# A change to a kernel

A Trainium2 kernel in raw Bass. Each change is traced through the code before it is run; then its result is given, and at the end why.

## The inputs

The reference program's inputs, by name, type and shape:

~~~text
x: float32 [2, 1024, 256]
cond_1024: float32 [2, 256]
L0_cond_w_q: float32 [256, 256]
L0_cond_b_q: float32 [256]
L0_cond_w_k: float32 [256, 256]
L0_cond_b_k: float32 [256]
L0_cond_w_v: float32 [256, 256]
L0_cond_b_v: float32 [256]
L0_cond_w_o: float32 [256, 256]
L0_cond_b_o: float32 [256]
L0_cond_w_f1: float32 [256, 1024]
L0_cond_b_f1: float32 [1024]
L0_cond_w_f2: float32 [1024, 256]
L0_cond_b_f2: float32 [256]
L0_cond_w_ada: float32 [256, 1536]
L0_cond_b_ada: float32 [1536]
~~~

## The kernel

This version passes the check below. Parts that the changes do not touch are left out, as marked.

~~~python
import math
from contextlib import ExitStack
import numpy as np
import concourse.bass as bass
from concourse import mybir
F32 = mybir.dt.float32
F16 = mybir.dt.float16
I32 = mybir.dt.int32
ALU = mybir.AluOpType
ACT = mybir.ActivationFunctionType
AX_X = mybir.AxisListType.X
P = 128
B, S, D, H, FF = 2, 1024, 256, 16, 1024
HD = D // H
KD = D // P
KF = FF // P
TILES = B * S // P
TB = TILES // B
CH = 2
HG = 4
RING = 3
QW = 512
GROUPS = B * (S // QW) * (H // HG)
KT = S // P
KTU = 2
UNITS = GROUPS * KT * KTU
UT = QW // P
LAYER_UNITS = TILES // UT
EPS = 1e-7
EPS2 = EPS * EPS
MAX_TANH = float(np.float32(1.0 - 1e-5))
A = math.atanh(MAX_TANH)
def _beta(a, b):
    return math.exp(math.lgamma(a) + math.lgamma(b) - math.lgamma(a + b))
C = _beta(HD / 2, 0.5) / _beta(D / 2, 0.5)
assert C * C > H and A * A / math.sqrt(HD) < 60
SH1, SC1, G1, SH2, SC2, G2 = range(6)
def _atanh_series():
    w = (0.5 - 0.5 * np.cos(np.pi * (np.arange(2000) + 0.5) / 2000)) / 9
    fit = np.polynomial.chebyshev.Chebyshev.fit(w, np.arctanh(np.sqrt(w)) / np.sqrt(w), 4)
    return [float(c) for c in fit.convert(kind=np.polynomial.Polynomial).coef]
ATANH = _atanh_series()
def group(g):
    n = H // HG
    return g // (2 * n), g // n % 2, g % n
def key_tile_order():
    first = [(g, kt) for part in (range(0, 4), range(4, 6), range(6, KT)) for g in range(2) for kt in part]
    return first + [(g, kt) for g in range(2, GROUPS) for kt in range(KT)]
ORDER = key_tile_order()
LAST = [ORDER.index((g, KT - 1)) for g in range(GROUPS)]
STAGES = [(g, *part) for part in ((0, 4), (4, 6), (6, KT)) for g in range(2)] + \
    [(g, 0, KT) for g in range(2, GROUPS)]
def timeline():
    fill = {}
    def put(unit, *jobs):
        for job in jobs:
            fill.setdefault(int(unit), []).append(job)
    out = [("ada", 0), ("ada_add", 0)] + [("ada", i) for i in range(1, 5)] + [("x_rstd", 0), ("u_all", 0)]
    out += [("uT", 0), ("za", 0), ("zv", 0), ("zb", 0)] + [("foldT", i) for i in range(4)] + [("ada", 5)]
    out += [("ada_add", i) for i in range(1, 5)]
    out += [("uT", 1), ("split", 0), ("ada_add", 5), ("parts", 0), ("za", 1), ("zv", 1), ("zb", 1), ("split", 1)]
    out += [("qkT", 0), ("qkT", 1), ("foldF", 0), ("uT", 2), ("parts", 1), ("za", 2), ("zv", 2), ("zb", 2)]
    out += [("foldF", 1), ("qkT", 2), ("qkT", 3), ("foldB", 0)]
    out += [("stage", 0), ("stage", 1), ("sums_zero", 0)]
    put(0, ("split", 2))
    put(4, ("parts", 2))
    put(6, ("uT", 3))
    put(7, ("za", 3))
    put(8, ("zv", 3))
    put(9, ("zb", 3))
    put(10, ("qkT", 4))
    put(11, ("qkT", 5), ("stage", 2), ("stage", 3))
    put(12, ("split", 3))
    put(14, ("parts", 3))
    put(21, ("qkT", 6))
    put(22, ("qkT", 7), ("stage", 4), ("stage", 5))
    put(23, ("x_stats", 1))
    put(25, ("x_norm", 1))
    put(29, ("x_rstd", 1))
    for c, n in zip(range(TB // CH, TILES // CH), PROJ_AT):
        for kind, later in PROJ_STEPS:
            put(n + later, (kind, c))
        put(n + QKT_STEPS[0], ("qkT", 2 * c))
        put(n + QKT_STEPS[1], ("qkT", 2 * c + 1))
    def layers(v, n, d):
        for kind, later in LAYER_STEPS:
            m = {"oT": 2, "y": 2, "u2T": 2, "ff": UT}.get(kind, 1)
            for i in range(m):
                put(n + (later + i * (2 if kind == "ff" else 1)) * d, (kind, m * v + i))
    for v, n in enumerate(LAYERS_AT):
        layers(v, n, LAYERS_PACE)
    layers(LAYER_UNITS - 1, UNITS + 8, 1)
    for n in range(UNITS):
        out.append(("exp", n))
        if n % KTU == KTU - 1 and n >= 2 * KTU - 1:
            out.append(("sums", n // KTU - 1))
        for g in range(GROUPS):
            if n == KTU * LAST[g] + 5:
                out.append(("acc", g))
            if n == KTU * LAST[g] + 8:
                out.append(("accT", g))
            if g >= 2 and n == KTU * LAST[g - 2] + 4:
                out.append(("stage", STAGES.index((g, 0, KT))))
        out += fill.pop(n, [])
    out += [("sums", UNITS // KTU - 1), ("acc", GROUPS - 1), ("accT", GROUPS - 1)]
    for n in sorted(fill):
        out += fill[n]
    return out
PROJ_AT = (31, 54, 77, 100)
PROJ_STEPS = (("u", 0), ("u_sq", 2), ("uT", 4), ("za", 6), ("zv", 8), ("zb", 9), ("split", 11), ("parts", 14))
QKT_STEPS = (20, 22)
LAYER_STEPS = (("oT", 0), ("y", 2), ("gy", 4), ("mid", 7), ("mid_tanh", 9), ("x1", 10), ("x1_norm", 14),
               ("x1_rstd", 18), ("u2", 21), ("u2_norm", 24), ("u2T", 24), ("ff", 26), ("end", 33), ("end_y", 36),
               ("end_norm", 39), ("end_tanh", 42))
LAYERS_AT = (74, 138, 202)
LAYERS_PACE = 1.2
TIMELINE = timeline()
SCORES, SUMS = 2, 6
def bank_of(kind, n):
    early = n < 2 if kind == "zb" else n < 4
    return {
        "ada": lambda: {0: SUMS, 5: SUMS + 1}.get(n, SCORES + n - 1), "uT": lambda: 0, "za": lambda: 1, "zv": lambda: 0,
        "zb": lambda: SUMS + 1 if early else 1, "foldT": lambda: SUMS, "foldF": lambda: SUMS,
        "foldB": lambda: SUMS, "qT": lambda: SCORES + 2 * (n % 2) if early else 0,
        "kT": lambda: SCORES + 1 + 2 * (n % 2) if early else 1, "accT": lambda: n % 2,
        "oT": lambda: n % 2, "y": lambda: n % 2, "u2T": lambda: n % 2, "ff": lambda: n % 2,
    }[kind]()
TOKEN_STEPS = ("x_rstd", "u_all", "u_sq", "x1_rstd", "mid", "mid_tanh", "u2_norm", "end", "end_norm", "end_tanh")
def uses_of_banks():
    at, count = {}, [0] * 8
    for kind, n in TIMELINE:
        keys = {"qkT": ("kT", "qT")}.get(kind, (kind,))
        if kind in ("ada", "uT", "za", "zv", "zb", "foldT", "foldF", "foldB", "qkT", "accT", "oT", "y", "u2T", "ff"):
            for key in keys:
                bank = bank_of(key, n)
                at[key, n] = (bank, count[bank])
                count[bank] += 1
    return at, count
BANK_USE, BANK_USES = uses_of_banks()
def build(nc, x, cond_t, w_ada, b_ada, w_qkv, b_qkv, w_o, b_o, w_f1, b_f1, b_f1_cols, w_f2, b_f2, out):
    with ExitStack() as ctx:
        def sb(name, shape, dt=F32):
            return ctx.enter_context(nc.sbuf_tensor(name, shape, dt))
        def sem(name):
            return ctx.enter_context(nc.semaphore(name))
# ... lines 146 to 164 left out
        lay = sb("lay", [P, 2, UT, D])
        small = sb("small", [P, 696])
        u_two = proj[:, 0:512].rearrange("p (t d) -> p t d", t=CH)
        uT = proj[:, 512:1024].rearrange("p (t k m) -> p t k m", t=CH, k=KD)
        z = proj[:, 1024:2560].rearrange("p (t n) -> p t n", t=CH)
        sq = proj[:, 2560:4096].rearrange("p (t n) -> p t n", t=CH)
        q_parts = proj[:, 2560:3584].bitcast(F16).rearrange("p (h s e) -> p h s e", s=4, e=HD)
        k_parts = proj[:, 3584:4608].bitcast(F16).rearrange("p (h s e) -> p h s e", s=4, e=HD)
        q_used = qT[:].bitcast(F32)[:, 0, :, 0:D]
        y_sb, x1 = q_used[:, 0:UT], q_used[:, UT:2 * UT]
        u2 = lay[:, 0]
        tT = lay[:, 1].rearrange("p t (k m) -> p t k m", k=KD)
        gz = lay[:, 1]
        pr = probs[:].rearrange("p r h q -> p (r h q)")
        w2w1 = pr[:, 0:4096].rearrange("p (f n) -> p f n", f=KF)
# ... lines 180 to 188 left out
        def u_of(c):
            return u_batch[:, CH * c:CH * (c + 1)] if CH * c < TB else u_two
        at = [0]
        def cols(n):
            at[0] += n
            return small[:, at[0] - n:at[0]]
        stats = cols(2 * TILES).rearrange("p (t s) -> p t s", s=2)
        x_n2, x_rstd, b1_n2 = cols(TILES), cols(TILES), cols(1)
        cols(1)
        cond_sb = cols(KD * B).rearrange("p (k b) -> p k b", k=KD)
# ... lines 199 to 205 left out
        s12, rs12, ts12 = cols(2 * UT), cols(2 * UT), cols(2 * UT)
        s1, s2, r_, r_s2 = s12[:, 0:UT], s12[:, UT:], rs12[:, 0:UT], rs12[:, UT:]
        s3, n_, al, y2, p_, a_, b_, t_, n2_1, rstd1, r2, usq2, d1, d2, r1 = (cols(UT) for _ in range(15))
        tanh_in, tanh_out, clip2_t = cols(UT), cols(UT), cols(UT)
        st1 = cols(2 * UT).rearrange("p (t s) -> p t s", s=2)
        wk_ps = ctx.enter_context(nc.psum_tensor("wk_ps", [P, 2, 512], F32))
        sc_ps = ctx.enter_context(nc.psum_tensor("sc_ps", [P, 2, 2, QW], F32))
        acc_ps = ctx.enter_context(nc.psum_tensor("acc_ps", [P, 2, QW], F32))
# ... lines 214 to 233 left out
        acc_ready = sem("acc_ready")
        gy_ready = sem("gy_ready")
        ysq_ready = sem("ysq_ready")
        u2_ready, u2sq_ready = sem("u2_ready"), sem("u2sq_ready")
        norm_ready, tanh_ready = sem("norm_ready"), sem("tanh_ready")
        out_ready, stored = sem("out_ready"), sem("stored")
        b1sq_ready = sem("b1sq_ready")
        logs_ready = sem("logs_ready")
# ... lines 242 to 245 left out
        ab_ready = sem("ab_ready")
        r2_ready, r1_ready = sem("r2_ready"), sem("r1_ready")
        dve_chain, pool_chain, act_chain = sem("dve_chain"), sem("pool_chain"), sem("act_chain")
        block = ctx.enter_context(nc.Block())
        def full(eng, key, n):
            bank, use = BANK_USE[key, n]
            eng.wait_ge(bank_full[bank], use + 1)
            return banks[bank], bank_free[bank]
        def drained(eng, key, n):
            bank, use = BANK_USE[key, n]
            eng.wait_ge(bank_free[bank], use + 1)
        def kz_sem(stage):
            return kz_ready[stage if stage < 6 else STAGES[stage][0] % 2]
        def on_pool(kind, n):
            return (kind in ("x_rstd", "u_sq") and n > 0
                    or kind in TOKEN_STEPS and kind not in ("x_rstd", "u_all", "u_sq") and n < LAYER_UNITS - 1)
        def token_step(work, kind, n):
            eng, mark, link, ts, mul, add = work.eng, work.mark, work.link, work.ts, work.mul, work.add
            def mobius_norm():
                link(ts(s12, s12, EPS2, ALU.max))
                work.rsqrt(rs12, s12, ts12)
                mark(ts(r_, r_, A, ALU.mult, 1.0, ALU.min))
                link(mul(n_, s2, r_s2))
                mul(tanh_in, n_, r_).then_inc(norm_ready, 1)
            def mobius_factors(x2, tanhs):
                mark(ts(b_, x2, -1.0, ALU.mult, 1.0, ALU.add))
                mark(ts(p_, s3, 2.0, ALU.mult))
                eng.wait_ge(tanh_ready, tanhs)
                link(mul(al, tanh_out, r_s2))
                mark(mul(y2, al, al))
                mark(mul(p_, p_, al))
                link(mul(b_, b_, al))
                mark(mul(y2, y2, s2))
                link(ts(p_, p_, 1.0, ALU.add))
                mark(add(a_, p_, y2))
                link(mul(t_, x2, y2))
                link(add(t_, t_, p_))
                ts(t_, t_, EPS, ALU.max).then_inc(ab_ready, 1)
            if kind in ("x_rstd", "x1_rstd"):
                eng.wait_ge(logs_ready, n + 1 if kind == "x_rstd" else B + n + 1)
                st, rstd = ((stats[:, TB * n:TB * (n + 1)], x_rstd[:, TB * n:TB * (n + 1)]) if kind == "x_rstd"
                            else (st1, rstd1))
                w = st.shape[1]
                t2, s = rowt[1][:, 0:w], rowt[3][:, 0:w]
                t1, t0 = rowt[0][:, 0:w], rowt[2][:, 0:w]
                link(mul(s, s, t2))
                link(mul(t1, s, s))
                link(mul(t1, t1, st[:, :, 1]))
                link(ts(t1, t1, 1e-6, ALU.add))
                work.rsqrt(t2, t1, t0)
                mul(rstd, s, t2).then_inc(rstd_ready, 1)
            elif kind in ("u_all", "u_sq"):
                w = TB if kind == "u_all" else CH
                eng.wait_ge(usq_ready, TB if kind == "u_all" else CH * (n + 1))
                if kind == "u_sq":
                    drained(eng, "zb", n - 1)
                work.clip(ru[:, 0:w], usq[:, 0:w], clip_t[:, 0:w]).then_inc(ru_ready, 1)
            elif kind == "mid":
                eng.wait_ge(ysq_ready, 2 * n + 1)
                mobius_norm()
            elif kind == "mid_tanh":
                eng.wait_ge(dots_ready, 3 * n + 1)
                mobius_factors(x_n2[:, UT * n:UT * (n + 1)], 2 * n + 1)
            elif kind == "u2_norm":
                eng.wait_ge(u2sq_ready, n + 1)
                work.clip(r2, usq2, clip2_t).then_inc(r2_ready, 1)
            elif kind == "end":
                eng.wait_ge(r2_ready, n + 1)
                eng.wait_ge(dots_ready, 3 * n + 2)
                drained(eng, "ff", UT * n + UT - 1)
                mark(mul(d2, d2, r2))
                link(mul(clip2_t, r2, r2))
                mark(mul(d1, d1, clip2_t))
                link(ts(d2, d2, 2.0, ALU.mult))
                link(add(d1, d1, d2))
                if n == 0:
                    eng.wait_ge(b1sq_ready, 1)
                link(ts(d1, d1, b1_n2, ALU.add))
                link(work.clip(r1, d1, clip2_t))
                mul(r2, r1, r2).then_inc(r1_ready, 1)
            elif kind == "end_norm":
                eng.wait_ge(ysq_ready, 2 * n + 2)
                mobius_norm()
            elif kind == "end_tanh":
                eng.wait_ge(dots_ready, 3 * n + 3)
                mobius_factors(n2_1, 2 * n + 2)
        @block.sync
        def _(sp):
            sp.dma_start(cond_sb, cond_t).then_inc(ld_cond, 16)
            for i in range(2):
                sp.dma_start(x_sb[:, 4 * i:4 * i + 4], x[:, 4 * i:4 * i + 4]).then_inc(ld_x[i], 16)
            for i in range(3):
                sp.dma_start(ada_sb[:, :, 512 * i:512 * (i + 1)], w_ada[:, :, 512 * i:512 * (i + 1)]
                             ).then_inc(ld_ada[i], 16)
            sp.dma_start(wqkv_sb[:], w_qkv).then_inc(ld_qkv, 16)
            sp.dma_start(w1_sb, w_f1).then_inc(ld_f1, 16)
            sp.dma_start(w2w1[:, :, 0:D], w_f2).then_inc(ld_f2, 16)
# ... lines 343 to 345 left out
            for kind, n in TIMELINE:
                if kind == "stage":
                    g, t0, t1 = STAGES[n]
                    b, _, hg = group(g)
# ... lines 350 to 355 left out
                    for odd in range(2):
                        rows = slice(64 * odd, 64 * odd + 64)
                        sp.dma_start(kz[rows, g % 2, odd::2, P * t0:P * t1],
                                     kT[rows, b, 2 * hg:2 * hg + 2, P * t0:P * t1]).then_inc(kz_sem(n), 16)
                elif kind == "end_tanh":
                    sp.wait_ge(out_ready, n + 1)
                    sp.dma_start(out[:, UT * n:UT * (n + 1)], u2).then_inc(stored, 16)
            sp.wait_ge(stored, 16 * LAYER_UNITS)
        @block.gpsimd
        def _(pool):
# ... lines 366 to 376 left out
            for kind, n in TIMELINE:
                if on_pool(kind, n):
                    token_step(work, kind, n)
                elif kind == "parts":
                    pool.wait_ge(heads_ready, n + 1)
                    f = ss[:, 0:CH * 3 * H].rearrange("p (t h) -> p t h", t=CH)
# ... lines 383 to 389 left out
        def _(act):
            act.dma_start(bada_sb, b_ada.partition_broadcast(P)).then_inc(ld_bada, 16)
            act.dma_start(bqkv_sb[:], b_qkv.partition_broadcast(P)).then_inc(ld_bqkv, 16)
            act.dma_start(b1c_sb, b_f1_cols).then_inc(ld_b1c, 16)
            act.dma_start(b1_sb, b_f1.partition_broadcast(P)).then_inc(ld_b1, 16)
            act.dma_start(bo_sb[:], b_o.partition_broadcast(P)).then_inc(ld_bo, 16)
            act.dma_start(b2_sb[:], b_f2.partition_broadcast(P)).then_inc(ld_b2, 16)
            def square(a, junk, total):
                return act.activation(junk, a, ACT.Square, accum_out=total)
            def copy(o, key, n):
                bank, freed = full(act, key, n)
                if o.dtype == F16:
                    bank = bank.bitcast(F16)
                if len(o.shape) == 3:
                    bank = bank.rearrange("p (h m) -> p h m", m=o.shape[2])
                act.activation(o, bank, ACT.Copy).then_inc(freed, 1)
            chain = 0
            tanhs = 0
            for kind, n in TIMELINE:
                if kind == "u_all":
                    for t in range(TB):
                        act.wait_ge(u_ready, t + 1)
                        square(u_batch[:, t], lay[:, t // UT, t % UT], usq[:, t:t + 1]).then_inc(usq_ready, 1)
                elif kind == "u_sq":
                    act.wait_ge(u_ready, CH * (n + 1))
                    for t in range(CH):
                        square(u_two[:, t], sq[:, 0, D * t:D * (t + 1)], usq[:, t:t + 1]).then_inc(usq_ready, 1)
                elif kind == "uT" and CH * n < TB:
                    copy(uT.rearrange("p t k m -> p (t k m)"), kind, n)
                elif kind == "foldT":
                    copy(w2w1[:, 2 * n:2 * n + 2, D:2 * D], kind, n)
                elif kind == "foldF":
                    copy(fg[:, n], kind, n)
                elif kind == "foldB":
                    copy(fg_row[:], kind, n)
                    act.wait_ge(ld_b1, 16)
                    square(b1_sb, b1_sb, b1_n2).then_inc(b1sq_ready, 1)
                elif kind == "split":
                    if n:
                        full(act, "qT", CH * n - 1)
                    for t in range(CH):
                        drained(act, ("zv", "zb")[t], n)
                        act.activation(sq[:, t], z[:, t], ACT.Square).then_inc(zsq_ready, 1)
                elif kind == "qkT" and n < TB:
                    copy(kT[:, 0, :, P * n:P * (n + 1)], "kT", n)
                    copy(qT[:, 0, :, P * n:P * (n + 1)], "qT", n)
                elif kind == "exp":
                    kt = n // KTU
                    act.wait_ge(scores_ready, n + 1)
                    if n % KTU == 0 and kt >= RING:
                        act.wait_ge(sums_done, kt - RING + 1)
                    act.activation(probs[:, kt % RING, 2 * (n % 2):2 * (n % 2) + 2], sc_ps[:, n % 2],
                                   ACT.Exp, scale=1.0 / math.sqrt(HD)).then_inc(probs_ready, 1)
                elif kind == "mid":
                    act.wait_ge(gy_ready, 2 * n + 1)
                    if n:
                        act.wait_ge(stored, 16 * n)
                    for i, (a, total) in enumerate(((y_sb, s1), (x1, s2))):
                        for t in range(UT):
                            last = square(a[:, t], (u2, gz)[i][:, t], total[:, t:t + 1])
                    last.then_inc(ysq_ready, 1)
                elif kind == "u2_norm":
                    act.wait_ge(u2_ready, n + 1)
                    for t in range(UT):
                        last = square(u2[:, t], y_sb[:, t], usq2[:, t:t + 1])
                    last.then_inc(u2sq_ready, 1)
                elif kind == "end_norm":
                    act.wait_ge(gy_ready, 2 * n + 2)
                    for i, (a, total) in enumerate(((y_sb, s1), (gz, s2))):
                        for t in range(UT):
                            if i:
                                act.wait_ge(act_chain, chain - UT + 1 + t)
                            last = square(a[:, t], u2[:, t], total[:, t:t + 1])
                            if not i:
                                last.then_inc(act_chain, 1)
                                chain += 1
                    last.then_inc(ysq_ready, 1)
                elif kind in ("mid_tanh", "end_tanh"):
                    tanhs += 1
                    act.wait_ge(norm_ready, tanhs)
                    act.activation(tanh_out, tanh_in, ACT.Tanh).then_inc(tanh_ready, 1)
        @block.tensor
        def _(pe):
            def take(key, n):
                bank, use = BANK_USE[key, n]
                if use:
                    pe.wait_ge(bank_free[bank], use)
                return banks[bank], bank_full[bank]
            def product(o, lhs, rhs):
                for k in range(KD):
                    mm = pe.matmul(o, lhs(k), rhs(k), start=(k == 0), stop=(k == KD - 1))
                return mm
            def turn(bank, tiles):
                i = 0
                for tile in tiles:
                    for k in range(KD):
                        mm = pe.transpose(bank[:, P * i:P * (i + 1)], tile[:, P * k:P * (k + 1)], identf[:])
                        i += 1
                return mm
            for kind, n in TIMELINE:
                if kind == "ada":
                    if n == 0:
                        pe.wait_ge(ld_cond, 16)
# ... lines 493 to 495 left out
                    product(bank, lambda k: cond_sb[:, k, n // 3:n // 3 + 1].to_broadcast([P, P]),
                            lambda k: ada_sb[:, k, 512 * (n % 3):512 * (n % 3 + 1)]).then_inc(filled, 1)
                elif kind == "foldT":
                    if n == 0:
                        pe.wait_ge(ld_f1, 16)
# ... lines 501 to 505 left out
                    mm.then_inc(filled, 1)
                elif kind in ("foldF", "foldB"):
                    bank, filled = take(kind, n)
                    if n == 0:
                        pe.wait_ge(ld_f2, 16)
                        pe.wait_ge(ld_b1c, 16)
                    for f in range(KF):
                        lhs = (w2w1[:, f, D + P * n:D + P * (n + 1)] if kind == "foldF"
                               else b1c_sb[:, f:f + 1].to_broadcast([P, P]))
                        mm = pe.matmul(bank, lhs, w2w1[:, f], start=(f == 0), stop=(f == KF - 1))
                    mm.then_inc(filled, 1)
                elif kind == "uT":
                    bank, filled = take(kind, n)
                    pe.wait_ge(u_ready, CH * (n + 1))
                    if n == 0:
                        pe.wait_ge(consts, 4)
                    turn(bank, [u_of(n)[:, t] for t in range(CH)]).then_inc(filled, 1)
                elif kind == "za":
                    if n == 0:
                        pe.wait_ge(ld_qkv, 16)
                    drained(pe, "uT", n)
                    bank, filled = take("za", n)
                    product(bank, lambda k: uT[:, 0, k], lambda k: wqkv_sb[:, k, 0:2 * D]).then_inc(filled, 1)
                elif kind == "zv":
                    bank, filled = take("zv", n)
                    for t in range(CH):
                        mm = product(bank[:, D * t:D * (t + 1)], lambda k: uT[:, t, k],
                                     lambda k: wqkv_sb[:, k, 2 * D:3 * D])
                    mm.then_inc(filled, 1)
                elif kind == "zb":
                    bank, filled = take("zb", n)
                    product(bank, lambda k: uT[:, 1, k], lambda k: wqkv_sb[:, k, 0:2 * D]).then_inc(filled, 1)
                elif kind == "qkT":
                    pe.wait_ge(parts_ready, n // CH + 1)
# ... lines 540 to 546 left out
                elif kind == "exp":
# ... lines 548 to 552 left out
                    for i, (sg, t0, _) in enumerate(STAGES):
                        if n % KTU == 0 and (g, kt) == (sg, t0):
                            pe.wait_ge(kz_sem(i), 32 * (g // 2 + 1) if g >= 2 else 32)
                    if n >= 2:
                        pe.wait_ge(probs_ready, n - 1)
# ... lines 558 to 595 left out
                elif kind == "u2T":
                    pe.wait_ge(u2_ready, n // 2 + 1)
                    bank, filled = take(kind, n)
                    turn(bank, [u2[:, 2 * (n % 2) + t] for t in range(2)]).then_inc(filled, 1)
                elif kind == "ff":
                    if n == 0:
# ... lines 602 to 606 left out
        def _(dve):
            work = Work(dve, dve_chain)
            mark, after, link, tt, ts, stt = work.mark, work.after, work.link, work.tt, work.ts, work.stt
            def dots(a, b, o, uses):
                if uses > 1:
                    dve.wait_ge(dots_ready, uses - 1)
                done = []
                for t in range(UT):
                    if t >= 2:
                        after(done[t - 2])
                    ins = dve.tensor_tensor_reduce(dump[:, t % 2], a(t), b(t), 1.0, 0.0, ALU.mult, ALU.add,
                                                   o[:, t:t + 1])
                    if t < UT - 1:
                        done.append(mark(ins))
                ins.then_inc(dots_ready, 1)
# ... lines 622 to 643 left out
            def row_norm(st, n2, w):
                t1, t2, n, s = (t[:, 0:w] for t in rowt[0:4])
                mean, var = st[:, :, 0], st[:, :, 1]
                link(tt(t1, mean, mean, ALU.mult))
                link(tt(t1, t1, var, ALU.add))
                mark(ts(n2, t1, float(D), ALU.mult))
                link(ts(t1, t1, float(D), ALU.mult, EPS2, ALU.max))
                work.rsqrt(t2, t1, n)
                link(tt(n, t1, t2, ALU.mult))
                link(ts(n, n, MAX_TANH, ALU.min))
                atanh(s, n, w).then_inc(logs_ready, 1)
            def row_stats(st, rows, w):
                last = [mark(dve.bn_stats(bn[:, t], rows[:, t])) for t in range(w)]
                for t in range(w):
                    after(last[t])
                    last[t] = mark(dve.bn_aggr(st[:, t], bn[:, t]))
                after(last[-1])
            def modulate(o, rows, st, rstd, scale, shift, w, u_sem, each):
                first = []
                for t in range(w + 1):
                    if t < w:
                        first.append(mark(stt(o(t), rows(t), st(t), scale, ALU.subtract, ALU.mult)))
                    if t:
                        after(first[t - 1])
                        row = stt(o(t - 1), o(t - 1), rstd(t - 1), shift, ALU.mult, ALU.add)
                        if each or t == w:
                            row.then_inc(u_sem, 1)
                        else:
                            mark(row)
            def mobius_ab(uses):
                dve.wait_ge(ab_ready, uses)
                link(dve.reciprocal(t_, t_))
                mark(tt(a_, a_, t_, ALU.mult))
                link(tt(b_, b_, t_, ALU.mult))
# ... lines 678 to 684 left out
            for kind, n in TIMELINE:
# ... lines 686 to 710 left out
                elif kind == "uT" and CH * n >= TB:
                    bank, freed = full(dve, kind, n)
                    dve.tensor_copy(uT.rearrange("p t k m -> p (t k m)"), bank).then_inc(freed, 1)
                elif kind in ("za", "zv", "zb"):
                    if n == 0:
# ... lines 716 to 724 left out
                    elif kind == "zv":
                        mark(stt(z[:, 0, 2 * D:], bank[:, 0:D], ru[:, t0:t0 + 1], bqkv_sb[:, 2 * D:],
                                 ALU.mult, ALU.add))
                        stt(z[:, 1, 2 * D:], bank[:, D:2 * D], ru[:, t0 + 1:t0 + 2], bqkv_sb[:, 2 * D:],
                            ALU.mult, ALU.add).then_inc(freed, 1)
                    else:
                        stt(z[:, 1, 0:2 * D], bank, ru[:, t0 + 1:t0 + 2], bqkv_sb[:, 0:2 * D],
                            ALU.mult, ALU.add).then_inc(freed, 1)
                elif kind == "split":
                    if n:
                        dve.wait_ge(values_ready, n)
# ... lines 736 to 744 left out
                    stt(ss[:, 0:nh].rearrange("p (s h) -> p s h", h=H),
                        rn[:, 0:nh].rearrange("p (s h) -> p s h", h=H), A,
                        rn[:, nh:].unsqueeze(2).to_broadcast([P, CH * 3, H]), ALU.mult, ALU.min
                        ).then_inc(heads_ready, 1)
                elif kind == "parts":
                    dve.wait_ge(heads_ready, n + 1)
                    f = ss[:, 0:CH * 3 * H].rearrange("p (t h) -> p t h", t=CH)
# ... lines 752 to 756 left out
                    for t in range(CH):
                        after(qk[t])
                        for s, parts in ((0, q_parts), (1, k_parts)):
                            his.append(mark(dve.tensor_copy(
                                parts[:, H * t:H * (t + 1), 0],
                                z[:, t, D * s:D * (s + 1)].rearrange("p (h e) -> p h e", e=HD))))
                    los = []
                    for t in range(CH):
                        for s, parts, lo in ((0, q_parts, 2), (1, k_parts, 1)):
                            after(his[2 * t + s])
                            los.append(mark(tt(parts[:, H * t:H * (t + 1), lo],
                                               z[:, t, D * s:D * (s + 1)].rearrange("p (h e) -> p h e", e=HD),
                                               parts[:, H * t:H * (t + 1), 0], ALU.subtract)))
                    mark(dve.tensor_copy(q_parts[:, :, 1], q_parts[:, :, 0]))
                    after(los[-1])
                    mark(dve.tensor_copy(q_parts[:, :, 3], q_parts[:, :, 2]))
                    dve.tensor_copy(k_parts[:, :, 2:4], k_parts[:, :, 0:2]).then_inc(parts_ready, 1)
                elif kind == "qkT" and n >= TB:
                    for key, dst in (("kT", kT), ("qT", qT)):
                        bank, freed = full(dve, key, n)
# ... lines 777 to 781 left out
                    dve.memset(acc_ps[:], 0.0).then_inc(sums_zeroed, 1)
                elif kind == "acc":
                    dve.wait_ge(sums_done, LAST[n] + 1)
                    if n:
                        full(dve, "accT", n - 1)
                    dve.tensor_copy(accT[:], acc_ps[:, n % 2]).then_inc(acc_ready, 1)
                elif kind == "accT":
                    b, qh, hg = group(n)
                    bank, freed = full(dve, kind, n)
                    rows = bank.rearrange("p (t h e) -> p t h e", h=HG, e=32)
                    link(dve.reciprocal(rden, rows[:, :, :, HD]))
                    o = attn[b][:, UT * qh:UT * (qh + 1), HG * HD * hg:HG * HD * (hg + 1)]
                    tt(o.rearrange("p t (h e) -> p t h e", e=HD), rows[:, :, :, 0:HD],
                       rden.unsqueeze(3).to_broadcast([P, UT, HG, HD]), ALU.mult).then_inc(freed, 1)
                elif kind in ("oT", "u2T"):
                    bank, freed = full(dve, kind, n)
                    dve.tensor_copy(tT[:, 2 * (n % 2):2 * (n % 2) + 2].rearrange("p t k m -> p (t k m)"), bank
                                    ).then_inc(freed, 1)
                elif kind == "y":
                    if n == 0:
                        dve.wait_ge(ld_bo, 16)
                    bank, freed = full(dve, kind, n)
                    mark(stt(y_sb[:, 2 * (n % 2)], bank[:, 0:D], 1.0 / C, bo_sb[:], ALU.mult, ALU.add))
                    stt(y_sb[:, 2 * (n % 2) + 1], bank[:, D:], 1.0 / C, bo_sb[:], ALU.mult, ALU.add).then_inc(freed, 1)
                elif kind == "gy":
                    drained(dve, "y", 2 * n + 1)
                    b = UT * n // TB
                    tt(x1, y_sb, mods[:, b, G1].unsqueeze(1).to_broadcast([P, UT, D]), ALU.mult).then_inc(gy_ready, 1)
                    dve.wait_ge(gy_ready, 2 * n + 1)
                    dots(lambda t: x1[:, t], lambda t: x_sb[:, UT * n + t], s3, 3 * n + 1)
                elif kind == "x1":
                    mobius_ab(2 * n + 1)
                    xa = [mark(ts(y_sb[:, t], x_sb[:, UT * n + t], a_[:, t:t + 1], ALU.mult)) for t in range(UT)]
                    for t in range(UT):
                        after(xa[t])
                        xa[t] = mark(stt(x1[:, t], x1[:, t], b_[:, t:t + 1], y_sb[:, t], ALU.mult, ALU.add))
                    after(xa[-1])
                    row_stats(st1, x1, UT)
                elif kind == "x1_norm":
                    row_norm(st1, n2_1, UT)
                elif kind == "u2":
                    b = UT * n // TB
                    if n:
                        dve.wait_ge(stored, 16 * n)
                    dve.wait_ge(rstd_ready, B + n + 1)
                    modulate(lambda t: u2[:, t], lambda t: x1[:, t], lambda t: st1[:, t, 0:1],
                             lambda t: rstd1[:, t:t + 1], mods[:, b, SC2], mods[:, b, SH2], UT,
                             u2_ready, False)
                    dve.wait_ge(u2_ready, n + 1)
                    dots(lambda t: u2[:, t], lambda t: fg_row[:, D:2 * D], d2, 3 * n + 2)
                elif kind == "ff":
                    bank, freed = full(dve, kind, n)
                    t = n % UT
                    if not t:
                        dve.wait_ge(u2sq_ready, n // UT + 1)
                    mark(dve.tensor_copy(y_sb[:, t], bank[:, 0:D]))
                    dve.wait_ge(dots_ready, 3 * (n // UT) + 2)
                    dve.tensor_tensor_reduce(dump[:, 0], u2[:, t], bank[:, D:2 * D], 1.0, 0.0, ALU.mult, ALU.add,
                                             d1[:, t:t + 1]).then_inc(freed, 1)
                    drained(dve, kind, n)
                elif kind == "end_y":
                    b = UT * n // TB
                    dve.wait_ge(r1_ready, n + 1)
                    if n == 0:
                        dve.wait_ge(ld_b2, 16)
                    rows = []
                    for t in range(UT):
                        rows.append(mark(stt(gz[:, t], fg_row[:, 0:D], r1[:, t:t + 1], b2_sb[:], ALU.mult, ALU.add)))
                    for t in range(UT):
                        after(rows[t])
                        rows[t] = mark(stt(y_sb[:, t], y_sb[:, t], r2[:, t:t + 1], gz[:, t], ALU.mult, ALU.add))
                    after(rows[-1])
                    tt(gz, y_sb, mods[:, b, G2].unsqueeze(1).to_broadcast([P, UT, D]), ALU.mult).then_inc(gy_ready, 1)
                    dve.wait_ge(gy_ready, 2 * n + 2)
                    dots(lambda t: gz[:, t], lambda t: x1[:, t], s3, 3 * n + 3)
                elif kind == "end_tanh":
                    if not on_pool(kind, n):
                        token_step(work, kind, n)
                    mobius_ab(2 * n + 2)
                    xa = [mark(stt(y_sb[:, t], x1[:, t], a_[:, t:t + 1], x_sb[:, UT * n + t], ALU.mult, ALU.add))
                          for t in range(UT)]
                    for t in range(UT):
                        after(xa[t])
                        last = stt(u2[:, t], gz[:, t], b_[:, t:t + 1], y_sb[:, t], ALU.mult, ALU.add)
                        if t < UT - 1:
                            mark(last)
                    last.then_inc(out_ready, 1)
class Work:
    def __init__(self, eng, chain, pool=False):
        self.eng, self.chain, self.pool, self.count = eng, chain, pool, 0
    def mark(self, ins):
        self.count += 1
        ins.then_inc(self.chain, 1)
        return self.count
    def after(self, n):
        self.eng.wait_ge(self.chain, n)
    def link(self, ins):
        self.after(self.mark(ins))
    def tt(self, o, a, b, op):
        return self.eng.tensor_tensor(o, a, b, op)
    def ts(self, o, a, s1, op1, s2=None, op2=None):
        if op2 is None:
            return self.eng.tensor_scalar(o, a, s1, None, op1)
        return self.eng.tensor_scalar(o, a, s1, s2, op1, op2)
    def stt(self, o, a, s, b, op1, op2):
        return self.eng.scalar_tensor_tensor(o, a, s, b, op1, op2)
    def mul(self, o, a, b):
        return self.tt(o, a, b, ALU.mult)
    def add(self, o, a, b):
        return self.tt(o, a, b, ALU.add)
    def rsqrt(self, y, a, t):
        self.link(self.ts(y.bitcast(I32), a.bitcast(I32), -0.5, ALU.mult, float(0x5F3759DF), ALU.add))
        for _ in range(3):
            self.link(self.mul(t, y, y))
            if self.pool:
                self.link(self.mul(t, t, a))
                self.link(self.ts(t, t, -0.5, ALU.mult, 1.5, ALU.add))
                self.link(self.mul(y, y, t))
            else:
                self.link(self.stt(t, t, -0.5, a, ALU.mult, ALU.mult))
                self.link(self.stt(y, t, 1.5, y, ALU.add, ALU.mult))
    def clip(self, r, n2, t):
        self.link(self.ts(n2, n2, EPS2, ALU.max))
        self.rsqrt(r, n2, t)
        return self.ts(r, r, A, ALU.mult, 1.0, ALU.min)
def kernel(x, cond_1024, L0_cond_w_q, L0_cond_b_q, L0_cond_w_k, L0_cond_b_k, L0_cond_w_v, L0_cond_b_v,
# ... lines 908 to 911 left out
    def rows(w):
        w = np.asarray(w)
        return np.ascontiguousarray(w.reshape(-1, P, w.shape[-1]).transpose(1, 0, 2))
# ... lines 915 to 928 left out
    ap = {k: nc.dram_tensor(k, a.shape, mybir.dt.from_np(a.dtype), kind="ExternalInput").ap()
          for k, a in arrays.items()}
    out = nc.dram_tensor("out_x", (P, TILES, D), F32, kind="ExternalOutput").ap()
# ... lines 932 to 937 left out
~~~

## The check

Each version is built for the chip and then run in the instruction-level simulator with its race detector on. The run must end, and the outputs must be finite and agree with the reference within bounds. A version can fail by a data race, a semaphore race, a deadlock, NaN or inf, wrong values, a read of memory that it has not written, or a refusal by the build. The simulator fills memory that was never written with NaN and refuses most reads of bytes that still belong to an earlier tile.

## Change 1, to the kernel above

~~~diff
--- before.py
+++ after.py
@@ -56,37 +56,23 @@
         for job in jobs:
             fill.setdefault(int(unit), []).append(job)
     out = [("ada", 0), ("ada_add", 0)] + [("ada", i) for i in range(1, 5)] + [("x_rstd", 0), ("u_all", 0)]
-    out += [("uT", 0), ("za", 0), ("zv", 0), ("zb", 0)] + [("foldT", i) for i in range(4)] + [("ada", 5)]
-    out += [("ada_add", i) for i in range(1, 5)]
-    out += [("uT", 1), ("split", 0), ("ada_add", 5), ("parts", 0), ("za", 1), ("zv", 1), ("zb", 1), ("split", 1)]
-    out += [("qkT", 0), ("qkT", 1), ("foldF", 0), ("uT", 2), ("parts", 1), ("za", 2), ("zv", 2), ("zb", 2)]
-    out += [("foldF", 1), ("qkT", 2), ("qkT", 3), ("foldB", 0)]
+    out += [("uT", 0), ("za", 0), ("zv", 0), ("zb", 0), ("ada_add", 1), ("ada_add", 2), ("split", 0)]
+    out += [("foldT", i) for i in range(4)] + [("ada", 5), ("ada_add", 3), ("ada_add", 4), ("uT", 1), ("ada_add", 5)]
+    out += [("parts", 0), ("za", 1), ("zv", 1), ("zb", 1), ("split", 1), ("qkT", 0), ("qkT", 1)]
+    out += [("foldF", 0), ("uT", 2), ("parts", 1), ("za", 2), ("zv", 2), ("zb", 2), ("split", 2)]
+    out += [("qkT", 2), ("qkT", 3), ("parts", 2), ("foldF", 1), ("foldB", 0)]
     out += [("stage", 0), ("stage", 1), ("sums_zero", 0)]
-    put(0, ("split", 2))
-    put(4, ("parts", 2))
-    put(6, ("uT", 3))
-    put(7, ("za", 3))
-    put(8, ("zv", 3))
-    put(9, ("zb", 3))
-    put(10, ("qkT", 4))
-    put(11, ("qkT", 5), ("stage", 2), ("stage", 3))
-    put(12, ("split", 3))
-    put(14, ("parts", 3))
-    put(21, ("qkT", 6))
-    put(22, ("qkT", 7), ("stage", 4), ("stage", 5))
-    put(23, ("x_stats", 1))
-    put(25, ("x_norm", 1))
-    put(29, ("x_rstd", 1))
+    for n, job in EARLY:
+        put(n, job)
     for c, n in zip(range(TB // CH, TILES // CH), PROJ_AT):
         for kind, later in PROJ_STEPS:
             put(n + later, (kind, c))
         put(n + QKT_STEPS[0], ("qkT", 2 * c))
         put(n + QKT_STEPS[1], ("qkT", 2 * c + 1))
     def layers(v, n, d):
-        for kind, later in LAYER_STEPS:
-            m = {"oT": 2, "y": 2, "u2T": 2, "ff": UT}.get(kind, 1)
-            for i in range(m):
-                put(n + (later + i * (2 if kind == "ff" else 1)) * d, (kind, m * v + i))
+        for kind, each, later in LAYER_STEPS:
+            for i, m in enumerate(later):
+                put(n + m * d, (kind, each * v + i))
     for v, n in enumerate(LAYERS_AT):
         layers(v, n, LAYERS_PACE)
     layers(LAYER_UNITS - 1, UNITS + 8, 1)
@@ -106,14 +92,22 @@
     for n in sorted(fill):
         out += fill[n]
     return out
-PROJ_AT = (31, 54, 77, 100)
-PROJ_STEPS = (("u", 0), ("u_sq", 2), ("uT", 4), ("za", 6), ("zv", 8), ("zb", 9), ("split", 11), ("parts", 14))
+EARLY = (
+    (0, ("uT", 3)), (0, ("za", 3)), (1, ("zv", 3)), (2, ("zb", 3)), (1, ("qkT", 4)), (2, ("qkT", 5)),
+    (3, ("split", 3)), (3, ("stage", 2)), (3, ("stage", 3)), (5, ("parts", 3)), (13, ("qkT", 6)), (14, ("qkT", 7)),
+    (14, ("stage", 4)), (14, ("stage", 5)), (14, ("x_stats", 1)), (16, ("x_norm", 1)), (19, ("x_rstd", 1)))
+PROJ_AT = (25, 50, 75, 100)
+PROJ_STEPS = (("u", 0), ("u_sq", 2), ("uT", 2), ("za", 5), ("zv", 6), ("zb", 7), ("split", 9), ("parts", 13))
 QKT_STEPS = (20, 22)
-LAYER_STEPS = (("oT", 0), ("y", 2), ("gy", 4), ("mid", 7), ("mid_tanh", 9), ("x1", 10), ("x1_norm", 14),
-               ("x1_rstd", 18), ("u2", 21), ("u2_norm", 24), ("u2T", 24), ("ff", 26), ("end", 33), ("end_y", 36),
-               ("end_norm", 39), ("end_tanh", 42))
-LAYERS_AT = (74, 138, 202)
-LAYERS_PACE = 1.2
+LAYERS_AT = (72, 136, 200)
+LAYERS_PACE = 1.0
+LAYER_STEPS = (
+    ("oT", 2, (0, 1)), ("y", 2, (3, 4)), ("gy", 1, (6,)), ("mid_sq", 4, (7, 8, 9, 10)), ("mid", 1, (10,)),
+    ("mid_tanh", 1, (14,)), ("x1", 1, (17,)), ("x1_norm", 1, (21,)), ("x1_rstd", 1, (26,)), ("u2", 1, (29,)),
+    ("u2_sq", 4, (32, 33, 34, 35)), ("u2_norm", 1, (35,)), ("u2T", 2, (32, 33)), ("ff", 4, (35, 37, 39, 41)),
+    ("end", 1, (42,)), ("end_y", 1, (46,)), ("end_sq", 4, (49, 50, 51, 52)), ("end_norm", 1, (52,)),
+    ("end_tanh", 1, (56,)))
+ON_POOL = 1
 TIMELINE = timeline()
 SCORES, SUMS = 2, 6
 def bank_of(kind, n):
@@ -258,7 +252,7 @@
             return kz_ready[stage if stage < 6 else STAGES[stage][0] % 2]
         def on_pool(kind, n):
             return (kind in ("x_rstd", "u_sq") and n > 0
-                    or kind in TOKEN_STEPS and kind not in ("x_rstd", "u_all", "u_sq") and n < LAYER_UNITS - 1)
+                    or kind in TOKEN_STEPS and kind not in ("x_rstd", "u_all", "u_sq") and n < ON_POOL)
         def token_step(work, kind, n):
             eng, mark, link, ts, mul, add = work.eng, work.mark, work.link, work.ts, work.mul, work.add
             def mobius_norm():
@@ -301,13 +295,13 @@
                     drained(eng, "zb", n - 1)
                 work.clip(ru[:, 0:w], usq[:, 0:w], clip_t[:, 0:w]).then_inc(ru_ready, 1)
             elif kind == "mid":
-                eng.wait_ge(ysq_ready, 2 * n + 1)
+                eng.wait_ge(ysq_ready, UT * (2 * n + 1))
                 mobius_norm()
             elif kind == "mid_tanh":
                 eng.wait_ge(dots_ready, 3 * n + 1)
                 mobius_factors(x_n2[:, UT * n:UT * (n + 1)], 2 * n + 1)
             elif kind == "u2_norm":
-                eng.wait_ge(u2sq_ready, n + 1)
+                eng.wait_ge(u2sq_ready, UT * (n + 1))
                 work.clip(r2, usq2, clip2_t).then_inc(r2_ready, 1)
             elif kind == "end":
                 eng.wait_ge(r2_ready, n + 1)
@@ -324,7 +318,7 @@
                 link(work.clip(r1, d1, clip2_t))
                 mul(r2, r1, r2).then_inc(r1_ready, 1)
             elif kind == "end_norm":
-                eng.wait_ge(ysq_ready, 2 * n + 2)
+                eng.wait_ge(ysq_ready, UT * (2 * n + 2))
                 mobius_norm()
             elif kind == "end_tanh":
                 eng.wait_ge(dots_ready, 3 * n + 3)
@@ -403,7 +397,6 @@
                 if len(o.shape) == 3:
                     bank = bank.rearrange("p (h m) -> p h m", m=o.shape[2])
                 act.activation(o, bank, ACT.Copy).then_inc(freed, 1)
-            chain = 0
             tanhs = 0
             for kind, n in TIMELINE:
                 if kind == "u_all":
@@ -440,30 +433,23 @@
                         act.wait_ge(sums_done, kt - RING + 1)
                     act.activation(probs[:, kt % RING, 2 * (n % 2):2 * (n % 2) + 2], sc_ps[:, n % 2],
                                    ACT.Exp, scale=1.0 / math.sqrt(HD)).then_inc(probs_ready, 1)
-                elif kind == "mid":
-                    act.wait_ge(gy_ready, 2 * n + 1)
-                    if n:
-                        act.wait_ge(stored, 16 * n)
-                    for i, (a, total) in enumerate(((y_sb, s1), (x1, s2))):
-                        for t in range(UT):
-                            last = square(a[:, t], (u2, gz)[i][:, t], total[:, t:t + 1])
-                    last.then_inc(ysq_ready, 1)
-                elif kind == "u2_norm":
-                    act.wait_ge(u2_ready, n + 1)
-                    for t in range(UT):
-                        last = square(u2[:, t], y_sb[:, t], usq2[:, t:t + 1])
-                    last.then_inc(u2sq_ready, 1)
-                elif kind == "end_norm":
-                    act.wait_ge(gy_ready, 2 * n + 2)
-                    for i, (a, total) in enumerate(((y_sb, s1), (gz, s2))):
-                        for t in range(UT):
-                            if i:
-                                act.wait_ge(act_chain, chain - UT + 1 + t)
-                            last = square(a[:, t], u2[:, t], total[:, t:t + 1])
-                            if not i:
-                                last.then_inc(act_chain, 1)
-                                chain += 1
-                    last.then_inc(ysq_ready, 1)
+                elif kind == "mid_sq":
+                    v, t = n // UT, n % UT
+                    act.wait_ge(gy_ready, 2 * v + 1)
+                    if v:
+                        act.wait_ge(stored, 16 * v)
+                    square(y_sb[:, t], u2[:, t], s1[:, t:t + 1])
+                    square(x1[:, t], gz[:, t], s2[:, t:t + 1]).then_inc(ysq_ready, 1)
+                elif kind == "u2_sq":
+                    v, t = n // UT, n % UT
+                    act.wait_ge(u2_ready, v + 1)
+                    square(u2[:, t], y_sb[:, t], usq2[:, t:t + 1]).then_inc(u2sq_ready, 1)
+                elif kind == "end_sq":
+                    v, t = n // UT, n % UT
+                    act.wait_ge(gy_ready, 2 * v + 2)
+                    square(y_sb[:, t], u2[:, t], s1[:, t:t + 1]).then_inc(act_chain, 1)
+                    act.wait_ge(act_chain, n + 1)
+                    square(gz[:, t], u2[:, t], s2[:, t:t + 1]).then_inc(ysq_ready, 1)
                 elif kind in ("mid_tanh", "end_tanh"):
                     tanhs += 1
                     act.wait_ge(norm_ready, tanhs)
@@ -794,6 +780,8 @@
                     tt(o.rearrange("p t (h e) -> p t h e", e=HD), rows[:, :, :, 0:HD],
                        rden.unsqueeze(3).to_broadcast([P, UT, HG, HD]), ALU.mult).then_inc(freed, 1)
                 elif kind in ("oT", "u2T"):
+                    if kind == "oT" and n >= 2:
+                        dve.wait_ge(out_ready, n // 2)
                     bank, freed = full(dve, kind, n)
                     dve.tensor_copy(tT[:, 2 * (n % 2):2 * (n % 2) + 2].rearrange("p t k m -> p (t k m)"), bank
                                     ).then_inc(freed, 1)
@@ -833,7 +821,7 @@
                     bank, freed = full(dve, kind, n)
                     t = n % UT
                     if not t:
-                        dve.wait_ge(u2sq_ready, n // UT + 1)
+                        dve.wait_ge(u2sq_ready, UT * (n // UT + 1))
                     mark(dve.tensor_copy(y_sb[:, t], bank[:, 0:D]))
                     dve.wait_ge(dots_ready, 3 * (n // UT) + 2)
                     dve.tensor_tensor_reduce(dump[:, 0], u2[:, t], bank[:, D:2 * D], 1.0, 0.0, ALU.mult, ALU.add,
~~~

### Trace

1. The diff, hunk by hunk.
 - `timeline()` head: `split 0`, `ada_add 1` and `ada_add 2`, `split 2`, `parts 2`, `foldF 1` move. `sq`/`q_parts` in `proj`, banks 0 to 7.
 - `EARLY`: chunk 3, stages 2 to 5 and batch-1 statistics come sooner.
 - `PROJ_AT`, `PROJ_STEPS`: chunks 4 to 7 shift; banks 0 and 1.
 - `LAYER_STEPS`, `LAYERS_AT`, pace 1.0: new kinds `mid_sq`, `u2_sq`, `end_sq`.
 - `ON_POOL = 1`: layer units 1 and 2 move their token steps from GpSimd to VectorE.
 - Waits on `ysq_ready`, `u2sq_ready` scale by UT = 4.
 - ACT squares are split per tile; `act_chain` counts `n + 1`.
 - DVE `oT` gains `wait_ge(out_ready, n // 2)`; `ff` waits `UT * (n // UT + 1)`.

2. Head order, forward waits. In ACT's `split`, `full(act, "qT", CH * n - 1)` makes split 2 wait for qT 3, while qkT 3 now follows split 2. Is it a cycle? PE reaches qkT 2 and 3 after zb 2. They need `parts_ready` 2 (DVE parts 1, before split 2). Their banks are 2,3 and 4,5, whose last users, qkT 0 and 1, ACT copies before split 2. zb 2 needs bank 1 freed of za 2, which DVE does before its own split 2. No cycle. Split 1 ahead of qkT 0 and 1 is the same shape: banks 2 to 5 were last used by ada 1 to 4, and `ada_add` 1 to 4 all precede split 1.

3. `sq` is `proj` 2560:4096 and overlaps `q_parts` (2560:3584) and half of `k_parts`. Could split 2 overwrite parts 1 before qkT 2 and 3 read them? ACT waits for bank_full of qT 3, and matmuls complete in program order, so the transposes are done. DVE's parts 2 then follows split 2's squares on DVE's side; the exact `zsq_ready` wait sits in left-out lines, and the order parts after split is unchanged.

4. Does split 0 now destroy something earlier in `proj`? It used to come after foldT and ada 5; now it precedes both. If `w1_sb` or `ada_sb` were a view of `proj` 2560:4096, ACT would write over operands still to be read. `ada_sb` spans 3072 columns. `w1_sb` spans 2048, and its definition is among lines 180 to 188, left out. `w2w1` takes `pr[:, 0:4096]`, and a ring of 3 x 4 x 512 has 2048 columns left, if that is where it lies. `bada_sb` was already read by `ada_add 5` after split 0 in the earlier version. This place stays undecided from the print, with no printed line that makes an overlap.

5. Banks 6 and 7. Bank 6 order: ada 0, foldT 0..3, foldF 0, foldF 1, foldB. Bank 7: zb 0, ada 5, zb 1. Does ada 5 wait for something later? It needs zb 0 freed by DVE, before `ada_add 1`. zb 1 needs ada 5 freed, and `ada_add 5` precedes it. `uses_of_banks` recounts from the new TIMELINE, so the numbers follow.

6. `EARLY`. Unit 0: uT 3 (bank 0), za 3 (bank 1). Unit 1: zv 3 (bank 0), qkT 4 (kT bank 1, qT bank 0). Unit 2: zb 3 (bank 1), qkT 5. Bank 1 order: za 3, kT 4, zb 3, kT 5. Consumers DVE, ACT, DVE, ACT each wait on bank_full, and PE's `take` waits for each free. `uT` keeps chunk 3 until uT 4 at 27, so zb 3 after qkT 4 reads the right data. Could ACT's uT 3 copy overwrite what zb 2 reads? PE issued the uT 3 transposes after zb 2, so full implies zb 2 done.
 Split 3 at unit 3 waits for qT 5 of unit 2. Stages 2 and 3 (tiles 4,5) follow qkT 5; they are first read at ORDER index 8, unit 16. Stages 4 and 5 follow qkT 7 at 14 and are read from index 12, unit 24.

7. Batch-1 chunks. `x_rstd 1` at 19 precedes `u` 4 at 25. u_sq at +2 makes ACT write junk in `sq[:, 0]` over q_parts. For chunk 4 ACT itself copied qT 7, so PE is done; for chunk 5, DVE copied qT 9 (unit 47) and then produced u_ready for chunk 5 (unit 50), which ACT waits for. `ru` on Pool: `drained(eng, "zb", n - 1)` covers the overwrite. qkT 15 stays at 122; stage 8 at 114 waits on it as its unchanged position implies, and group 8 is first read at unit 128.

8. Layer placement. GROUPS = 16, UNITS = 256. accT 3 is at 2*31+8 = 70, oT 0 at 72; accT 7 at 134, oT 2 at 136; accT 11 at 198, oT 4 at 200; unit 3 starts at 264, after accT 15. `y_sb` and `x1` overlay the first query half of batch 0; groups 0 to 3 used it, and `attn` from accT 3 depends on those scores.
 end_tanh is at +56: 128, 192, 256; the next oT is at 136, 200, 264. So `wait_ge(out_ready, n // 2)`: oT 2 wants 1, oT 4 wants 2, oT 6 wants 3, each already issued by DVE. No self-block. It orders the copy into `tT` after the reads of `gz`, the same bytes.

9. Square counts. `mid_sq` n = 0..3 gives ysq_ready 4; `mid` 0 waits 4*(1) = 4. `end_sq` 0..3 gives 8; end_norm 0 waits 8. Unit 1: 12 and 16. Unit 3: 28 and 32. `u2sq_ready`: 4, 8, 12, 16 against `UT * (n + 1)`, and ff uses the same. Within a unit the squares are put before `mid`, `u2_norm` and `end_norm` at the same number, so waits point backwards.
 The first square of each mid pair has no increment. ScalarE is strict FIFO by the Trainium skill, and the second square's increment follows it; other tiles' columns do not collide.

10. `act_chain`: end_sq n increments, then waits n + 1: 0 gives 1, 15 gives 16. The second write of `u2[:, t]` is therefore after the first. `chain` has no remaining reader.

11. Removed waits: `gy_ready` 2n+1, `stored` 16n, `u2_ready` n+1, `gy_ready` 2n+2 all return with v = n // UT. For unit 1, n = 4: `stored` 16, matching one store. Does u2_sq's junk in `y_sb[:, t]` meet a DVE reader? x1 finished with `y_sb` before u2, and ff writes `y_sb` only after all four squares.

12. Pool to DVE hand-over, now after unit 0. Scratch `s12`, `r2`, `tanh_in`: could DVE write while Pool reads? DVE waited ab_ready, rstd_ready and r1_ready from unit 0. `b1sq_ready` is awaited only at n == 0, on Pool; DVE's `end` 1 reads `b1_n2` after `r1_ready` 1, which follows that wait. DVE's `rsqrt` branch uses `stt`, legal there. The DVE dispatch line is left out, but on_pool's false case for n = 3 already ran there, and `end_tanh` prints its own test.

13. Mixed increments: rstd_ready comes from DVE, Pool, Pool, then DVE. DVE's `u2` 0 waits for 3 before its own x1_rstd 1, so order holds. norm_ready, ab_ready and r1_ready pass over the same way.

14. Weighing. The riskiest new access is split 0's write of `sq` ahead of foldT, resting on a hidden view; among printed lines, split 2's overwrite of `q_parts` is closed by `full(act, "qT", CH * n - 1)`. No count, bank or wait broke. The forecast is a pass, with a race through hidden aliasing as the main alternative.

Verdict before the run: it passes the check (chance of passing: 79 in 100).

### Result

The version passed the check.

## Why change 1 passed

A near version failed with a data race:

~~~text
RaceCondition: Single-core race (core 0)
WRITE(lay) without proper synchronization with prior op READ(lay) which is DVE instruction #1086, but this WRITE is only synchronized with DVE instructions through #1085.
Prior Instruction I-5845 : DVE TensorScalarPtr wait:S[dve_chain]>=848 out=[dt.float32@lay_set:[[2048, 128], [1, 256]]] in=[dt.float32@lay_set+1024:[[2048, 128], [1, 256]], dt.float32@small_set+608:[[696, 128], [1, 1]], dt.float32@qT_set:[[8192, 128], [1, 256]]] op0=AluOpType.mult reverse0=False op1=AluOpType.add reverse1=False apply_transpose=False is_tensor_scalar_addr=False is_scalar_tensor_tensor=True is_tensor_tensor_scan=False negate_second_output=False  update:S[dve_chain]++1
[cut]
~~~

From that version to this one:

~~~diff
--- before.py
+++ after.py
@@ -781,4 +781,6 @@
                        rden.unsqueeze(3).to_broadcast([P, UT, HG, HD]), ALU.mult).then_inc(freed, 1)
                 elif kind in ("oT", "u2T"):
+                    if kind == "oT" and n >= 2:
+                        dve.wait_ge(out_ready, n // 2)
                     bank, freed = full(dve, kind, n)
                     dve.tensor_copy(tT[:, 2 * (n % 2):2 * (n % 2) + 2].rearrange("p t k m -> p (t k m)"), bank
~~~

The weakest place is the hand-over from `end_tanh` 2 to `oT` 6. `tT` and `gz` are both `lay[:, 1]`. In `end_tanh`, the last loop reads `gz[:, t]`; after its first row the only chain waits are `after(xa[t])`, for marks made before that loop.

The new `LAYER_STEPS` puts `end_tanh` 2 at 200 + 56 = 256, after the loop over 256 units and after `accT` 15. `oT` 6 follows at 264, and `full` supplies only a TensorE semaphore. The added `dve.wait_ge(out_ready, n // 2)` asks for 3, which the last row of `end_tanh` 2 gives.

The near version lacks that wait. Its message names a DVE read at `lay_set+1024` with output `lay_set`: `gz[:, 0]` into `u2[:, 0]`. Synchronization through #1085 fits `after(xa[3])`, with #1086 the first final row. The message cuts off the writer; likely it is the `oT` 6 copy into `tT[:, 0:2]`.

The kernel before the change lacks the wait too. There `end_tanh` 2 fell at int(202 + 50.4) = 252, and the `link` in `accT` 15 came between. For `oT` 2 and 4, `accT` 7 at 134 and `accT` 11 at 198 still do this. The message does not show the writer, but the added wait on DVE for a DVE semaphore removed the race: the checker wants a wait or an explicit drain even between two conflicting DVE instructions. The effect on a chip was not run.

The trace in hindsight. The forecast was right. Step 8 decided it: it quotes the `out_ready` wait, counts 1, 2 and 3, and says it orders the copy after the reads of `gz`. It did not see that only unit 3's copies, `oT` 6 and `oT` 7, depend on it, though it noted that unit 3 follows `accT` 15. One step is false. Step 7: "stage 8 at 114" — group 8 is `("stage", 12)`, put at 2 * 55 + 4 = 114; stage 8 is group 4, put at 2 * 23 + 4 = 50.

Step 14 ranked a hidden overlap with `split` 0 as riskiest. That rested on step 4's unseen views, and the pass settles the doubt for the simulator. The left-out `zsq_ready` wait in step 3 and the DVE dispatch line in step 12 also raised no fault.

To carry over. When a schedule change moves jobs past the end of a loop, list the waits that used to fall between a buffer's last reader and its next writer, on the same engine too. Check the last unit separately, since here only its `oT` 6 and `oT` 7 had lost the wait in between.
